# A change to a kernel

A Trainium2 kernel in raw Bass. Each change is traced through the code before it is run; then its result is given, and at the end why.

## The inputs

From the reference program:

~~~python
kernel_name = 'mk_early_fusion_d1_tok_img256_r4_aef951'
~~~

The reference program's inputs, by name, type and shape:

~~~text
x: float32 [4, 64, 56, 56]
txt: float32 [4, 77, 64]
L0_tok_W1: float32 [576, 64]
L0_tok_b1: float32 [64]
L0_tok_W2: float32 [64, 576]
L0_tok_b2: float32 [576]
L0_tok_W3: float32 [576, 64]
L0_tok_b3: float32 [64]
L0_attn_W_Q: float32 [64, 64]
L0_attn_W_V: float32 [64, 64]
L0_attn_W_O: float32 [64, 64]
L0_ffn_gate_w: float32 [64, 8]
L0_ffn_gate_b: float32 [8]
L0_ffn_W1: float32 [8, 64, 128]
L0_ffn_b1: float32 [8, 128]
L0_ffn_W2: float32 [8, 128, 64]
L0_ffn_b2: float32 [8, 64]
~~~

## The kernel

This version passes the check below. Parts that the changes do not touch are left out, as marked.

~~~python
from contextlib import ExitStack
import numpy as np
import concourse.bass as bass
from concourse import mybir
ALU = mybir.AluOpType
ACT = mybir.ActivationFunctionType
AX = mybir.AxisListType
F32 = mybir.dt.float32
F32R = mybir.dt.float32r
B, C, HW, TXT = 4, 64, 56, 77
PW = HW + 2
SEQ = HW * HW + TXT
TP = 2 * HW
UR = 8
UN = UR * HW
UT = UN // TP
UPI = HW // UR
UNITS = B * UPI
TI = UPI * UT
TT = TI + 1
NT = B * TT
NU = NT // UT
XA_IMG = 3424
XH_IMG = 3368
STEP = UR * PW
CHUNKS = 5
E, HID = 8, 128
LEVELS = 3
EPS_LN, EPS_L2, EPS_VAR = 1e-5, 1e-8, 1e-6
SCALE = 1.0 / 8.0
PSTEPS = UNITS
# ... lines 32 to 45 left out
STARTS, HAAR = haar_rows()
NSEG = len(STARTS)
NF = NSEG - 1
NV = NF + 1
NSUM = TT + NF
def rho_schedule():
    low, out = 1e-9, []
    while low < 1 - 1e-7:
        r = 2 / (1 + low)
        out.append(r)
        low = 1 - (1 - r * low) ** 2
    return out + [1.0] * (PSTEPS - len(out))
SMALL = {}
TABLE = {}
# ... lines 60 to 64 left out
NSMALL = _at
# ... lines 66 to 71 left out
NTABLE = _at
WORK = 5008 + NTABLE
def make_tables():
    f = np.float32
    small = np.zeros((128, NSMALL), f)
    def put(arr, spans, name, value):
        a, b = spans[name]
        value = np.asarray(value, f).reshape(len(value), -1)
        arr[:value.shape[0], a:b] = value
# ... lines 81 to 83 left out
    put(small, SMALL, "rho", np.tile(np.array(rho_schedule())[None], (128, 1)))
    put(small, SMALL, "basis", HAAR @ HAAR.T)
    put(small, SMALL, "ones", np.ones((128, C)))
    put(small, SMALL, "rank", np.tile(np.arange(E, 0, -1)[None], (128, 1)))
# ... lines 88 to 121 left out
    return small, table, seg_rows.reshape(NSEG, TT * TP)
def is_zero(m):
    return isinstance(m, int) and m == 0
def build(nc, pair, txt, tok_w1, tok_b1, tok_w2, tok_b2, tok_w3, tok_b3, wq, wq_t, wv, wo_t,
          gate_w, gate_b, ffn_w1, ffn_b1, ffn_w2, ffn_b2, small, table, seg_rows, out):
    ctx = ExitStack()
    with ctx:
        def sb(name, cols, dt=F32):
            return ctx.enter_context(nc.sbuf_tensor(name, [128, cols], dt))
        def sem(name):
            return ctx.enter_context(nc.semaphore(name))
# ... lines 133 to 144 left out
        ps = ctx.enter_context(nc.psum_tensor("ps", [128, 8, 512], F32))
        def sm(name, rows=128):
            a, b = SMALL[name]
            return small_sb[0:rows, a:b]
        tb0 = WORK - NTABLE
        def tab(name, rows=TP):
            a, b = TABLE[name]
            return work[0:rows, tb0 + a:tb0 + b]
        def grid(ap, inner):
            return ap.rearrange("p (t c) -> p t c", c=inner)
        ident = sm("ident")
# ... lines 156 to 170 left out
        qkvh, qkvl = wts[:, 0:256], wts[:, 256:512]
# ... lines 172 to 186 left out
        qkv = [grid(work[0:TP, 512 + i * 768:512 + (i + 1) * 768], 192) for i in range(2)]
        prod = grid(work[0:TP, 2048:2816], 192)
        mcos = work[0:TP, 2816:3328].rearrange("p (t g d) -> p t g d", g=4, d=32)
        msin = work[0:TP, 3328:3840].rearrange("p (t g d) -> p t g d", g=4, d=32)
        rot = [work[0:TP, 3840 + i * 512:3840 + (i + 1) * 512] for i in range(2)]
        unit_n = nrm[0:TP, 3 * NT:3 * NT + 64]
        root_u = [unit_n[:, i * 8:(i + 1) * 8] for i in range(2)]
        inv_u = [unit_n[:, 16 + i * 8:24 + i * 8] for i in range(2)]
        tmp_u = unit_n[:, 32:40]
        dots_u = [unit_n[:, 40 + i * 12:52 + i * 12].rearrange("p (t c) -> p t c", c=3) for i in range(2)]
        segw = [work[0:TP, 4864 + i * 72:4864 + (i + 1) * 72] for i in range(2)]
        assert 5008 <= tb0
        tok_hl = [stack[0:TP, i * 512:(i + 1) * 512] for i in range(2)]
        tok_t = [stack[:, 1024 + i * UN:1024 + (i + 1) * UN] for i in range(2)]
        inv = nrm[0:TP, 0:2 * NT]
        dot_qk = nrm[0:TP, 2 * NT:3 * NT]
        NR = TT * B * NV
# ... lines 204 to 236 left out
        carry_rows = nc.dram_tensor("carry_rows", [B, TT, C], F32, kind="Internal").ap()
# ... lines 238 to 250 left out
        def tiles(buf, start, n, inner=C):
            return grid(buf[:, bass.ds(start * inner, n * inner)], inner)
        def window(buf, lo, hi, off):
            return buf[lo:hi, bass.ds(off, STEP)].rearrange("p (r w) -> p r w", w=PW)[:, :, 0:HW]
        def tile_major(buf, width):
            return buf.rearrange("p (t c) -> p t c", c=width)
        def spread(ap, n):
            return ap.unsqueeze(2).to_broadcast([ap.shape[0], ap.shape[1], n])
        def rope_table(name, r, text):
            if text:
                return tab(name)[:, TI * 32:TT * 32].unsqueeze(1).unsqueeze(1).to_broadcast([TP, UT, 4, 32])
            return tab(name)[:, bass.ds(r * 32, UT * 32)].rearrange("p (t d) -> p t d", d=32).unsqueeze(2)\
                .to_broadcast([TP, UT, 4, 32])
        def rows_of(buf, j, text):
            if text:
                return tiles(buf[0:TP, :], B * TI, B)
            return buf[0:TP, 0:B * TI * C].rearrange("p (b t c) -> p b t c", b=B, c=C)[:, :, bass.ds(j, 1), :]\
                .rearrange("p b o c -> p b (o c)")
        @block.sync
        def _(sp):
# ... lines 271 to 292 left out
            sp.dma_start(work[:, tb0:tb0 + NTABLE], table).then_inc(s["d_table"], 16)
            sp.wait_ge(s["q_xn"], NU)
            sp.dma_start(segr, seg_rows).then_inc(s["d_segr"], 16)
            sp.wait_ge(s["f_carry"], 1)
# ... lines 297 to 300 left out
            sp.dma_start(crow[:, 0:B * TI * C].rearrange("o (b k) -> o b k", b=B),
                         carry_rows[:, 0:TI, :].rearrange("(o b) t c -> o b (t c)", o=1)).then_inc(s["d_carry"], 16)
            sp.dma_start(crow[:, B * TI * C:NT * C].rearrange("o (b c) -> o b c", b=B),
                         carry_rows[:, TI:TT, :].rearrange("(o b) t c -> o b (t c)", o=1)).then_inc(s["d_carry"], 16)
            sp.wait_ge(s["y_h"], TT)
            sp.wait_ge(s["y_ps"], TT)
# ... lines 307 to 311 left out
            with sp.Fori(0, UNITS) as m:
# ... lines 313 to 315 left out
                sp.dma_start(dst, tiles(h[0:TP, :], m * UT, UT)).then_inc(s["d_out"], 16)
            sp.wait_ge(s["e_out"], NU)
            for b in range(B):
                k = B * TI + b
                sp.dma_start(out[b, HW * HW:SEQ, :], h[0:TXT, k * C:(k + 1) * C]).then_inc(s["d_out"], 16)
            sp.wait_ge(s["d_out"], 16 * (UNITS + B))
        def wait(eng, name, value):
            if not (isinstance(value, int) and value <= 0):
                eng.wait_ge(s[name], value)
        def pipeline(eng, body, units, lead, lag):
            first = lag + 3 + (lag + 3) % 2
            pairs = (units - lead - first) // 2
            end = first + 2 * pairs
            for i in range(-lead, first):
                body(i, i % 2, lambda u: 0 <= u < units)
            with eng.Fori(first // 2, end // 2) as j:
                body(2 * j, 0, lambda u: True)
                body(2 * j + 1, 1, lambda u: True)
            for i in range(end, units + lag):
                body(i, i % 2, lambda u: 0 <= u < units)
        def tile_stats(eng, k):
            return eng.bn_stats(bn[:, bass.ds(k * 6, 6)], h[0:TP, bass.ds(k * C, C)])
        def norm_stats(eng, name, step0):
            count = [step0]
            def then(ins):
                count[0] += 1
                ins.then_inc(s[name], 1)
                eng.wait_ge(s[name], count[0])
# ... lines 344 to 349 left out
            then(eng.scalar_tensor_tensor(out=vare, in0=rstd, scalar=C / 4.0, in1=vare, op0=ALU.mult, op1=ALU.add))
            eng.tensor_scalar(vare, vare, 1.0 / C, EPS_LN, ALU.mult, ALU.add).then_inc(s[name], 1)
            eng.wait_ge(s[name + "_root"], 1)
            count[0] += 1
# ... lines 354 to 359 left out
        def _(pe):
            def conv(off, last=False):
                n = 0
                for w in (w1h, w1l):
                    for tap in range(9):
                        mm = pe.matmul(ps[:, 0, 0:UN], w[:, tap * 128:(tap + 1) * 128],
                                       window(xh, 0, 128, off + (tap // 3) * PW + tap % 3),
                                       start=(n == 0), stop=(n == 17))
                        n += 1
                mm.then_inc(s["h1_ps"], 1)
# ... lines 370 to 376 left out
            pe.wait_ge(s["p_chain"], 1)
            pe.transpose(ps[0:1, 7, 64:128], rowsum, ident[0:C, 0:C]).then_inc(s["p_init"], 1)
            pe.wait_ge(s["p_chain"], 2)
            pe.matmul(ps[0:C, 7, 128:129], sm("ones", 1)[:, 0:C], rowmax[0:1, :], start=True, stop=True)\
              .then_inc(s["p_init"], 1)
            def unit(n, last):
# ... lines 383 to 389 left out
                if not last:
                    b = (n + 1) // UPI
                    pe.wait_ge(s["x_hi"], b + 1)
                    pe.wait_ge(s["x_lo"], b + 1)
                    conv((n + 1) * STEP + b * (XH_IMG - UPI * STEP))
                pe.wait_ge(s["r_ready"], n + 1)
                pe.matmul(ps[:, 7, 128:192], xtx, resid, start=True, stop=True)
# ... lines 397 to 399 left out
                for t in range(UT):
                    for k in range(CHUNKS):
                        mm = pe.matmul(ps[0:TP, 6, t * C:(t + 1) * C],
                                       gated[:, k * UN + t * TP:k * UN + (t + 1) * TP],
                                       w3_sb[:, k * C:(k + 1) * C], start=(k == 0), stop=(k == CHUNKS - 1))
                mm.then_inc(s["o_ps"], 1)
            with pe.Fori(0, UNITS - 1) as n:
                unit(n, False)
            unit(UNITS - 1, True)
            pe.wait_ge(s["x_ready"], UNITS + 1)
            pe.matmul(ps[:, 0, 0:C], sm("dup_i", C), a_in, start=True, stop=True)
            pe.matmul(ps[:, 0, C:2 * C], sm("dup_i", C), xt, start=True, stop=True)
            pe.matmul(ps[:, 0, 2 * C:3 * C], wv_sb, wo_sb, start=True, stop=True)
            pe.matmul(ps[:, 0, 3 * C:4 * C], wv_sb, wo_sb, start=True, stop=True).then_inc(s["w_ps"], 1)
            def attention(i, p, live):
                q = 1 - p
                if live(i + 1):
                    m = i + 1
                    wait(pe, "q_lo", m + 1)
                    wait(pe, "q_t", m - 1)
                    for t in range(UT):
                        mm = pe.transpose(ps[:, 1 + q, t * TP:(t + 1) * TP],
                                          tok_hl[q][:, t * 128:(t + 1) * 128].bitcast(F32), ident[0:TP, 0:TP])
                    mm.then_inc(s["q_tps"], 1)
                if live(i - 2):
                    m = i - 2
                    text = isinstance(m, int) and m == NU - 1
                    wait(pe, "q_rot", m + 1)
                    wait(pe, "q_segw", m + 1)
                    wait(pe, "q_racc", m - 1)
                    for t in range(UT):
                        o = ps[:, 5 + 2 * p, t * 18:(t + 1) * 18] if text else ps[:, 5 + 2 * p, 0:18]
                        mm = pe.matmul(o, rot[p][:, t * 128:(t + 1) * 128], segw[p][:, t * 18:(t + 1) * 18],
                                       start=(text or t == 0), stop=(text or t == UT - 1))
                    mm.then_inc(s["q_rsum"], 1)
                if live(i - 1):
                    m = i - 1
                    text = isinstance(m, int) and m == NU - 1
                    r = TI if text else m % UPI * UT
                    wait(pe, "q_sb", m + 1)
                    wait(pe, "q_vacc", m - 1)
                    for t in range(UT):
                        j = r if text else r + t
                        o = ps[0:C, 6 * p, t * NSUM:(t + 1) * NSUM] if text else ps[0:C, 6 * p, 0:NSUM]
                        mm = pe.matmul(o, qkv[q][:, t, 128:192], tab("sums")[:, bass.ds(j * NSUM, NSUM)],
                                       start=(text or t == 0), stop=(text or t == UT - 1))
                    mm.then_inc(s["q_vsum"], 1)
                if live(i + 1):
                    m = i + 1
                    wait(pe, "q_t", m + 1)
                    if is_zero(m):
                        pe.wait_ge(s["w_ready"], 1)
                    wait(pe, "q_sb", m)
                    for t in range(UT):
                        for n, w in enumerate((qkvh, qkvl)):
                            mm = pe.matmul(ps[0:TP, 3 + t // 2, t % 2 * 256:t % 2 * 256 + 256],
                                           tok_t[q][:, t * TP:(t + 1) * TP], w, start=(n == 0), stop=(n == 1))
                    mm.then_inc(s["q_ps"], 1)
            pe.wait_ge(s["d_table"], 16)
            pipeline(pe, attention, NU, 2, 3)
            pe.wait_ge(s["q_racc"], NU)
            pe.wait_ge(s["q_vacc"], NU)
            pe.matmul(ps[0:C, 0, 0:72], ident[:, C:128], seg_q[:, :], start=True, stop=True)\
              .then_inc(s["f_ps"], 1)
            pe.wait_ge(s["f_sb"], 1)
            for b in range(B):
                mm = pe.matmul(ps[0:NSEG, 1, b * NSEG:(b + 1) * NSEG], seg_q[0:C, b * 18:b * 18 + NSEG],
                               ks0[:, b * 18 + NSEG:(b + 1) * 18], start=True, stop=True)
            mm.then_inc(s["f_ps"], 1)
            pe.wait_ge(s["f_sb"], 2)
            for b in range(B):
                mm = pe.matmul(ps[0:NSEG, 2, b * NSEG:(b + 1) * NSEG], qk9[:, b * NSEG:(b + 1) * NSEG],
                               sm("basis", NSEG), start=True, stop=True)
            mm.then_inc(s["f_ps"], 1)
            pe.wait_ge(s["f_sb"], 3)
            for b in range(B):
# ... lines 476 to 478 left out
            for b in range(B):
                mm = pe.transpose(ps[0:TT, 3, b * C:(b + 1) * C], seg_v[0:C, b * NSUM:b * NSUM + TT], ident[0:C, 0:C])
            mm.then_inc(s["f_ps"], 1)
            pe.wait_ge(s["f_vsb"], 1)
            for b in range(B):
                mm = pe.matmul(ps[0:B * NF, 4, b * C:(b + 1) * C], vpick[:, b * 32:(b + 1) * 32], ident[0:C, 0:C],
                               start=True, stop=True)
            mm.then_inc(s["f_ps"], 1)
# ... lines 487 to 494 left out
            def attend(i, p, live):
                q = 1 - p
                if live(i + 1):
                    wait(pe, "y_dwr", i + 2)
                    wait(pe, "y_dwt", i)
                    pe.transpose(ps[0:B * NF, q, 0:TP], dwr[q], ident[0:TP, 0:TP]).then_inc(s["y_dps"], 1)
                if live(i):
                    text = isinstance(i, int) and i == TI
                    wait(pe, "y_sum", i - 1)
                    v = (tiles(vals[0:TP + 1, :], B * TI, B) if text else
                         vals[0:TP + 1, 0:B * TI * C].rearrange("p (b t c) -> p b t c", b=B, c=C)
                         [:, :, bass.ds(i, 1), :].rearrange("p b o c -> p b (o c)"))
                    pe.matmul(ps[0:TP, 2 + p, 0:256], tab("prefix", TP + 1), v, start=True, stop=True)
                    wait(pe, "y_dwt", i + 1)
                    pe.matmul(ps[0:TP, 4 + p, 0:256], dwT[p], vseg, start=True, stop=True).then_inc(s["y_ps"], 1)
# ... lines 510 to 556 left out
            def hidden(m, e):
                pe.matmul(ps[:, e % 4, 0:UN], ew1h[:, e * HID:(e + 1) * HID], all_t[:, bass.ds(m * UN, UN)],
                          start=True, stop=False)
                pe.matmul(ps[:, e % 4, 0:UN], ew1l[:, e * HID:(e + 1) * HID], all_t[:, bass.ds(m * UN, UN)],
                          start=False, stop=True).then_inc(s["e_h"], 1)
            def experts(m, first, last):
                for e in range(E):
                    if e < E - 2:
                        hidden(m, e + 2)
                    elif not last:
                        hidden(m + 1, e + 2 - E)
                    if e % 4 == 0 and not first:
                        pe.wait_ge(s["e_used"], 2 * m + e // 4 - 1)
                    pe.wait_ge(s["e_g"], E * m + e + 1)
# ... lines 571 to 578 left out
            experts(0, True, False)
            with pe.Fori(1, NU - 1) as m:
                experts(m, False, False)
            experts(NU - 1, False, True)
        @block.scalar
        def _(act):
            def round_image(b):
                act.wait_ge(d_img[b], 16)
                act.activation(xh[0:C, b * XH_IMG:b * XH_IMG + PW * PW],
                               xa[0:C, b * XA_IMG + PW:b * XA_IMG + PW + PW * PW], ACT.Copy).then_inc(s["x_hi"], 1)
            def hidden_layer(n):
                act.wait_ge(s["h1_ps"], n + 1)
                act.activation(hid, ps[:, 0, 0:UN], ACT.Relu, bias=b1_sb).then_inc(s["h1_relu"], 1)
            def gates_of(n):
                for k in range(CHUNKS):
                    act.wait_ge(s["s_ps"], CHUNKS * n + k + 1)
                    act.activation(gates[:, k * UN:(k + 1) * UN], ps[:, 1 + k, 0:UN], ACT.Sigmoid,
                                   bias=b2_sb[:, k:k + 1]).then_inc(s["s_sig"], 1)
            act.wait_ge(s["d_small"], 16)
            act.activation(tiny, sm("two_i")[:, 0:1], ACT.Sigmoid)
            round_image(0)
            act.wait_ge(s["d_tokw"], 128)
            hidden_layer(0)
            for b in range(B):
                gates_of(b * UPI)
                hidden_layer(b * UPI + 1)
                if b + 1 < B:
                    round_image(b + 1)
                with act.Fori(b * UPI + 1, (b + 1) * UPI - (b == B - 1)) as n:
                    gates_of(n)
                    hidden_layer(n + 1)
            gates_of(UNITS - 1)
            act.wait_ge(s["ln1"], 7)
            act.activation(rstd, vare, ACT.Sqrt).then_inc(s["ln1_root"], 1)
            def attention(i, p, live):
                q = 1 - p
                if live(i - 1):
                    wait(act, "q_dots", i)
                    wait(act, "q_invs", i - 2)
                    act.activation(root_u[q].rearrange("p (t c) -> p t c", c=2), dots_u[q][:, :, 0:2], ACT.Sqrt)\
                       .then_inc(s["q_root"], 1)
                if live(i + 1):
                    m = i + 1
                    wait(act, "q_tps", m + 1)
                    wait(act, "q_ps", m - 1)
                    act.activation(tok_t[q], ps[:, 1 + q, 0:UN], ACT.Copy).then_inc(s["q_t"], 1)
                if live(i):
                    wait(act, "q_sb", i + 1)
                    wait(act, "q_dots", i)
                    act.activation(prod[:, :, 0:128], qkv[p][:, :, 0:128], ACT.Square).then_inc(s["q_sq"], 1)
                if live(i + 2):
                    m = i + 2
                    wait(act, "q_xn", m + 1)
                    wait(act, "q_tps", m - 1)
                    act.activation(tile_major(tok_hl[p], 128)[:, :, 0:C], tile_major(xn[p], C), ACT.Copy)\
                       .then_inc(s["q_hi"], 1)
                if live(i + 1):
                    m = i + 1
                    ps_u = ps[0:TP, 3:5, :].rearrange("p b (t c) -> p b t c", c=256)
                    wait(act, "q_ps", m + 1)
                    wait(act, "q_vsum", m - 1)
                    wait(act, "q_rot", m - 1)
                    act.activation(qkv[q].rearrange("p (b t) c -> p b t c", b=2), ps_u[:, :, :, 0:192], ACT.Copy)
                    act.activation(vals[0:TP, bass.ds(m * UT * C, UT * C)].rearrange("p (b t c) -> p b t c", b=2, c=C),
                                   ps_u[:, :, :, 128:192], ACT.Copy).then_inc(s["q_sb"], 1)
            pipeline(act, attention, NU, 2, 3)
            act.wait_ge(s["f_pow"], 1)
            act.activation(mean3, mean2, ACT.Sqrt).then_inc(s["f_pow"], 1)
            act.wait_ge(s["f_exp"], 1)
            act.activation(ex, dev, ACT.Exp).then_inc(s["f_exp"], 1)
            act.wait_ge(s["f_dw"], 1)
            def attend(i, p, live):
                q = 1 - p
                if live(i + 1):
                    wait(act, "y_dps", i + 2)
                    wait(act, "y_ps", i)
                    act.activation(dwT[q], ps[0:B * NF, q, 0:TP], ACT.Copy).then_inc(s["y_dwt"], 1)
                if live(i + 2):
                    wait(act, "y_dps", i + 1)
                    act.activation(dwr[p], dwt[:, bass.ds((i + 2) * 32, 32)], ACT.Copy).then_inc(s["y_dwr"], 1)
            pipeline(act, attend, TT, 2, 2)
            act.wait_ge(s["ln2"], 7)
            act.activation(rstd, vare, ACT.Sqrt).then_inc(s["ln2_root"], 1)
            def route(i, p, live):
                q = 1 - p
                if live(i + 1):
                    wait(act, "g_tps", i + 2)
                    act.activation(all_t[:, bass.ds((i + 1) * UN, UN)], ps[:, q, 0:UN], ACT.Copy)\
                       .then_inc(s["g_t"], 1)
                if live(i + 2):
# ... lines 669 to 672 left out
                if live(i):
                    wait(act, "g_ps", i + 1)
                    wait(act, "g_lps", i - 1)
                    act.activation(logit_s[p], ps[0:E, 2 + p, 0:UN], ACT.Copy).then_inc(s["g_sb"], 1)
            pipeline(act, route, NU, 2, 2)
            act.wait_ge(s["g_exp"], 1)
            act.activation(prob, pick, ACT.Exp).then_inc(s["g_exp"], 1)
            act.activation(tiny, sm("two_i")[:, 0:1], ACT.Gelu)
            act.wait_ge(s["g_bias"], 15)
            with act.Fori(0, NU) as m:
                for e in range(E):
                    act.wait_ge(s["e_h"], E * m + e + 1)
                    act.activation(act_g[e % 4], ps[:, e % 4, 0:UN], ACT.Gelu, bias=eb1_sb[:, e:e + 1])\
                       .then_inc(s["e_g"], 1)
        @block.gpsimd
        def _(pool):
            pool.memset(h[0:TP, B * TI * C:NT * C], 0.0).then_inc(s["z_text"], 1)
            pool.wait_ge(s["z_text"], 1)
            for b in range(1, B):
                pool.wait_ge(s["x_up"], b + 1)
                up = xh[C:128, b * XH_IMG:b * XH_IMG + PW * PW]
                pool.tensor_tensor(up, xa[C:128, b * XA_IMG:b * XA_IMG + PW * PW], up.bitcast(F32),
                                   ALU.subtract).then_inc(s["x_lo"], 1)
            pool.wait_ge(s["x_lo"], B)
            pool.wait_ge(s["d_table"], 16)
            def attention(i, p, live):
                if live(i):
                    text = isinstance(i, int) and i == NU - 1
                    wait(pool, "q_sb", i + 1)
                    wait(pool, "q_dots", i)
                    pool.tensor_tensor(prod[:, :, 128:192], qkv[p][:, :, 0:64], qkv[p][:, :, 64:128], ALU.mult)\
                        .then_inc(s["q_qk"], 1)
                    wait(pool, "q_rot", i)
                    pool.tensor_tensor(mcos, qkv[p][:, :, 0:128].rearrange("p t (g d) -> p t g d", d=32),
                                       rope_table("cos", TI if text else i % UPI * UT, text), ALU.mult)\
                        .then_inc(s["q_cos"], 1)
                if live(i + 2):
                    wait(pool, "q_hi", i + 3)
                    t3 = tile_major(tok_hl[p], 128)
                    pool.tensor_tensor(t3[:, :, C:128], tile_major(xn[p], C), t3[:, :, 0:C].bitcast(F32),
                                       ALU.subtract).then_inc(s["q_lo"], 1)
            pipeline(pool, attention, NU, 2, 3)
            pool.wait_ge(s["f_dw"], 1)
            def attend(i, p, live):
                if live(i):
                    text = isinstance(i, int) and i == TI
                    wait(pool, "y_h", i - 1)
                    pool.tensor_tensor(grid(self_part[p], C), rows_of(vals, i, text),
                                       spread(wdiag[:, bass.ds(i * B, B)], C), ALU.mult).then_inc(s["y_self"], 1)
                    wait(pool, "y_self", i + 1)
                    pool.tensor_tensor(grid(self_part[p], C), grid(self_part[p], C), rows_of(h, i, text), ALU.add)\
                        .then_inc(s["y_self2"], 1)
            pipeline(pool, attend, TT, 2, 2)
            def route(i, p, live):
                if live(i + 2):
                    wait(pool, "g_hi", i + 3)
                    t3 = tile_major(hl2[p], 128)
                    pool.tensor_tensor(t3[:, :, C:128], tile_major(xn[p], C), t3[:, :, 0:C], ALU.subtract)\
                        .then_inc(s["g_lo"], 1)
            pipeline(pool, route, NU, 2, 2)
        @block.vector
        def _(dve):
            dve.wait_ge(s["d_tokw"], 128)
            for n, (hi, lo, raw) in enumerate(((w1h, w1l, w1_raw), (w2h, w2l, w2_raw))):
                dve.tensor_copy(hi, raw).then_inc(s["w_split"], 1)
                dve.wait_ge(s["w_split"], 2 * n + 1)
                dve.tensor_tensor(lo, raw, hi.bitcast(F32), ALU.subtract).then_inc(s["w_split"], 1)
            def split_image(b):
                dve.wait_ge(d_img[b], 16)
                up = xh[C:128, b * XH_IMG:b * XH_IMG + PW * PW]
                src = xa[C:128, b * XA_IMG:b * XA_IMG + PW * PW]
                dve.tensor_copy(up, src).then_inc(s["x_up"], 1)
                if b == 0:
                    dve.wait_ge(s["x_up"], 1)
                    dve.tensor_tensor(up, src, up.bitcast(F32), ALU.subtract).then_inc(s["x_lo"], 1)
            split_image(0)
            def split_hidden(n):
                dve.wait_ge(s["h1_relu"], n + 1)
                dve.tensor_copy(hl, hid).then_inc(s["h1_step"], 1)
                dve.wait_ge(s["h1_step"], n + 1)
                dve.tensor_tensor(hl[C:128, :], hid[C:128, :], hl[C:128, :].bitcast(F32), ALU.subtract)\
                   .then_inc(s["hl_ready"], 1)
            split_hidden(0)
            dve.wait_ge(s["p_init"], 1)
            dve.tensor_reduce(rowsum, ps[0:C, 7, 0:C], AX.X, ALU.add, apply_absolute_value=True)\
               .then_inc(s["p_chain"], 1)
            dve.wait_ge(s["p_init"], 2)
            dve.tensor_reduce(rowmax[0:1, :], ps[0:1, 7, 64:128], AX.X, ALU.max).then_inc(s["p_chain"], 1)
            dve.wait_ge(s["p_init"], 3)
            dve.tensor_scalar(bound, ps[0:C, 7, 128:129], 1e-30, None, ALU.max).then_inc(s["p_chain"], 1)
# ... lines 763 to 767 left out
            def tokenizer(n, last):
                off = n * STEP + (n // UPI) * (XA_IMG - UPI * STEP)
                for k in range(CHUNKS):
# ... lines 771 to 783 left out
                    if k == 1:
# ... lines 785 to 787 left out
                        dve.wait_ge(s["p_chain"], n + 5)
                        dve.tensor_tensor(resid, sm("two_i", C), resid, ALU.subtract).then_inc(s["r_ready"], 1)
                if not last:
                    split_hidden(n + 1)
# ... lines 792 to 796 left out
                dve.tensor_tensor(tiles(h[0:TP, :], n * UT, UT), grid(ps[0:TP, 6, 0:UT * C], C),
                                  b3_sb.unsqueeze(1).to_broadcast([TP, UT, C]), ALU.add).then_inc(s["o_out"], 1)
            def stats_of(n):
                for t in range(UT):
                    tile_stats(dve, n * UT + t)
            for b in range(B):
                tokenizer(b * UPI, False)
                if b:
                    stats_of(b * UPI - 1)
                if b + 1 < B:
                    split_image(b + 1)
                with dve.Fori(b * UPI + 1, (b + 1) * UPI - (b == B - 1)) as n:
                    tokenizer(n, False)
                    stats_of(n - 1)
            tokenizer(UNITS - 1, True)
            stats_of(UNITS - 2)
            dve.wait_ge(s["w_ps"], 1)
            dve.tensor_copy(qkvh, ps[:, 0, 0:256]).then_inc(s["w_hi"], 1)
            dve.wait_ge(s["w_hi"], 1)
            dve.tensor_tensor(qkvl, ps[:, 0, 0:256], qkvh.bitcast(F32), ALU.subtract).then_inc(s["w_ready"], 1)
            dve.wait_ge(s["o_out"], UNITS)
            dve.wait_ge(s["d_txt"], 64)
            stats_of(UNITS - 1)
            for b in range(B - 1):
                tile_stats(dve, B * TI + b)
            tile_stats(dve, NT - 1).then_inc(s["ln_bn"], 1)
            dve.wait_ge(s["ln_bn"], 1)
            norm_stats(dve, "ln1", 0)
            dve.wait_ge(s["d_table"], 16)
            def centre(m, p, step, taken):
                wait(dve, taken, m - 1)
                dve.tensor_tensor(grid(xn[p], C), tiles(h[0:TP, :], m * UT, UT), spread(mean[:, bass.ds(m * UT, UT)], C),
                                  ALU.subtract).then_inc(s[step], 1)
            def scale(m, p, step, ready):
                wait(dve, step, m + 1)
                dve.tensor_tensor(grid(xn[p], C), grid(xn[p], C), spread(rstd[:, bass.ds(m * UT, UT)], C),
                                  ALU.mult).then_inc(s[ready], 1)
            def attention(i, p, live):
                q = 1 - p
                def refine(n):
                    if not live(i - 1):
                        return
                    m = i - 1
                    r0, r1, r2 = root_u[q], inv_u[q], tmp_u
                    if n:
                        wait(dve, "q_small", 6 * m + n)
                    if n == 0:
                        wait(dve, "q_root", m + 1)
                        ins = dve.tensor_scalar(r2, r0, 1e-18, None, ALU.add)
                    elif n == 1 or n == 5:
                        ins = dve.reciprocal(r1, r2)
                    elif n == 2:
                        ins = dve.tensor_tensor(r2.rearrange("p (t c) -> p t c", c=2), dots_u[q][:, :, 0:2],
                                                r1.rearrange("p (t c) -> p t c", c=2), ALU.mult)
                    elif n == 3:
                        ins = dve.tensor_tensor(r2, r2, r0, ALU.add)
                    else:
                        ins = dve.tensor_scalar(r2, r2, 0.5, EPS_L2, ALU.mult, ALU.add)
                    ins.then_inc(s["q_small"], 1)
                refine(0)
                if live(i + 2):
                    centre(i + 2, p, "q_cen", "q_lo")
                refine(1)
                text = isinstance(i, int) and i == NU - 1
                if live(i):
                    wait(dve, "q_sb", i + 1)
                    wait(dve, "q_rot", i)
                    dve.tensor_tensor(msin, qkv[p][:, :, 0:128].rearrange("p t (g d) -> p t g d", d=32),
                                      rope_table("sin", TI if text else i % UPI * UT, text), ALU.mult)\
                       .then_inc(s["q_sin"], 1)
                refine(2)
                if live(i + 2):
                    scale(i + 2, p, "q_cen", "q_xn")
                refine(3)
                if live(i):
                    wait(dve, "q_sq", i + 1)
                    wait(dve, "q_qk", i + 1)
                    dve.tensor_reduce(dots_u[p], prod.rearrange("p t (g c) -> p t g c", c=C), AX.X,
                                      ALU.add).then_inc(s["q_dots"], 1)
                refine(4)
                ro = rot[p].rearrange("p (t q g d) -> p t q g d", q=2, g=2, d=32)
                mc = mcos.rearrange("p t (q g) d -> p t q g d", g=2)
                ms = msin.rearrange("p t (q g) d -> p t q g d", g=2)
                if live(i):
                    wait(dve, "q_cos", i + 1)
                    wait(dve, "q_sin", i + 1)
                    wait(dve, "q_rsum", i - 1)
                    dve.tensor_tensor(ro[:, :, :, 0], mc[:, :, :, 0], ms[:, :, :, 1], ALU.subtract)
                refine(5)
                if live(i):
                    dve.tensor_tensor(ro[:, :, :, 1], ms[:, :, :, 0], mc[:, :, :, 1], ALU.add)\
                       .then_inc(s["q_rot"], 1)
                for m, name, used, sums, src, w in (
                        (i - 3, "q_racc", "q_rsum", seg_q[:, :], ps[:, 5 + 2 * q], 18),
                        (i - 2, "q_vacc", "q_vsum", seg_v[0:C, :], ps[0:C, 6 * q], NSUM)):
                    if live(m):
                        wait(dve, used, m + 1)
                        wait(dve, name, m)
                        last = isinstance(m, int) and m == NU - 1
                        dst = sums if last else sums[:, bass.ds(m // UPI * w, w)]
                        dve.tensor_tensor(dst, dst, src[:, 0:B * w] if last else src[:, 0:w], ALU.add)\
                           .then_inc(s[name], 1)
                if live(i - 1):
                    m = i - 1
                    last = isinstance(m, int) and m == NU - 1
                    wait(dve, "q_small", 6 * m + 6)
                    wait(dve, "q_rsum", m - 1)
                    if last:
                        ind = tab("seg")[:, TI * NSEG:TT * NSEG].unsqueeze(1).unsqueeze(1)\
                            .to_broadcast([TP, UT, 2, NSEG])
                    else:
                        ind = tab("seg")[:, bass.ds(m % UPI * UT * NSEG, UT * NSEG)]\
                            .rearrange("p (t g) -> p t g", g=NSEG).unsqueeze(2).to_broadcast([TP, UT, 2, NSEG])
                    dve.tensor_tensor(segw[q].rearrange("p (t q g) -> p t q g", q=2, g=NSEG), ind,
                                      inv_u[q].rearrange("p (t c) -> p t c", c=2).unsqueeze(3)
                                      .to_broadcast([TP, UT, 2, NSEG]), ALU.mult).then_inc(s["q_segw"], 1)
                    dve.tensor_copy(inv[:, bass.ds(m * UT * 2, UT * 2)], inv_u[q])
                    dve.tensor_copy(dot_qk[:, bass.ds(m * UT, UT)], dots_u[q][:, :, 2]).then_inc(s["q_invs"], 1)
            dve.memset(seg_q[:, :], 0.0)
            dve.memset(seg_v[:, :], 0.0).then_inc(s["f_dve"], 1)
            dve.wait_ge(s["f_dve"], 1)
            pipeline(dve, attention, NU, 2, 3)
            dve.memset(vpick, 0.0).then_inc(s["f_dve"], 1)
            dve.wait_ge(s["q_racc"], NU)
            dve.wait_ge(s["q_vacc"], NU)
            dve.wait_ge(s["f_dve"], 2)
            for b in range(B):
                ins = dve.tensor_copy(vpick[:, b * 32 + b * NF:b * 32 + (b + 1) * NF],
                                      seg_v[0:C, b * NSUM + TT:(b + 1) * NSUM])
            ins.then_inc(s["f_vsb"], 1)
            for n, (dst, src) in enumerate(((ks0, ps[0:C, 0, 0:72]), (qk9, ps[0:NSEG, 1, 0:B * NSEG]),
                                            (bq9, ps[0:NSEG, 2, 0:B * NSEG]))):
                dve.wait_ge(s["f_ps"], n + 1)
                dve.tensor_copy(dst, src).then_inc(s["f_sb"], 1)
            dve.wait_ge(s["f_ps"], 4)
            dve.tensor_scalar(far9, ps[0:NSEG, 0, 0:B * NF], SCALE, None, ALU.mult).then_inc(s["f_sb"], 1)
# ... lines 933 to 937 left out
            def then(ins):
                step[0] += 1
                ins.then_inc(s["f_dve"], 1)
                dve.wait_ge(s["f_dve"], step[0])
            v4 = val.rearrange("p (t b j) -> p t b j", b=B, j=NV)
            d3 = dot_qk
            i3 = inv.rearrange("p (t c) -> p t c", c=2)
            then(dve.tensor_tensor(mean1, i3[:, :, 0], i3[:, :, 1], ALU.mult))
            then(dve.scalar_tensor_tensor(out=mean2, in0=d3, scalar=SCALE, in1=mean1, op0=ALU.mult, op1=ALU.mult))
            dve.tensor_copy(v4[:, 0:TI, :, NF], mean2[:, 0:B * TI].rearrange("p (b t) -> p t b", b=B))
            dve.tensor_copy(v4[:, TI, :, NF], mean2[:, B * TI:NT])
            dve.wait_ge(s["f_far"], 1)
            dve.tensor_copy(v4[:, 0:16, :, 0:NF],
# ... lines 951 to 953 left out
            def rows(ap):
                return ap.rearrange("p (t b j) -> p t b j", b=B, j=NV)
            def flat(ap):
                return ap.rearrange("p (n j) -> p n j", j=NV)
            def per_pos(name, width):
                return tab(name).rearrange("p (t j) -> p t j", j=width).unsqueeze(2).to_broadcast([TP, TT, B, width])
            def per_row(ap):
                return ap.unsqueeze(2).to_broadcast([TP, NT, NV])
            def by_pos(ap):
                return ap.rearrange("p (t b) -> p t b", b=B)
# ... lines 964 to 966 left out
            then(dve.tensor_tensor(rows(sqv), v4, per_pos("count", NV), ALU.mult))
            then(dve.tensor_reduce(mean1, flat(sqv), AX.X, ALU.add))
            then(dve.tensor_tensor(by_pos(mean1), by_pos(mean1), inv_n, ALU.mult))
            then(dve.tensor_tensor(flat(dev), flat(val), per_row(mean1), ALU.subtract))
# ... lines 971 to 983 left out
            then(dve.tensor_reduce(mean1, flat(dev), AX.X, ALU.max))
            dve.tensor_tensor(flat(dev), flat(dev), per_row(mean1), ALU.subtract).then_inc(s["f_exp"], 1)
            dve.wait_ge(s["f_exp"], 2)
            then(dve.tensor_tensor(rows(sqv), rows(ex), per_pos("count", NV), ALU.mult))
# ... lines 988 to 996 left out
            dve.tensor_tensor(d4, d4, per_pos("before", NF), ALU.mult).then_inc(s["f_dw"], 1)
            def attend(i, p, live):
                if live(i):
                    text = isinstance(i, int) and i == TI
                    wait(dve, "y_ps", i + 1)
                    wait(dve, "y_h", i - 1)
                    dve.tensor_tensor(grid(far_part[p], C), grid(ps[0:TP, 2 + p, 0:256], C),
                                      spread(wown[:, bass.ds(i * B, B)], C), ALU.mult).then_inc(s["y_far"], 1)
                    wait(dve, "y_far", i + 1)
                    dve.tensor_tensor(far_part[p], far_part[p], ps[0:TP, 4 + p, 0:256], ALU.add).then_inc(s["y_sum"], 1)
                    wait(dve, "y_sum", i + 1)
                    wait(dve, "y_self2", i + 1)
                    dve.tensor_tensor(rows_of(h, i, text), grid(far_part[p], C), grid(self_part[p], C), ALU.add)\
                       .then_inc(s["y_h"], 1)
                if live(i - 2):
                    if not live(i):
                        wait(dve, "y_h", i - 1)
                    for b in range(B):
                        tile_stats(dve, b * TI + i - 2)
            pipeline(dve, attend, TI, 2, 2)
            dve.wait_ge(s["y_h"], TI)
            attend(TI, TI % 2, lambda u: u == TI)
            dve.wait_ge(s["y_h"], TT)
# ... lines 1020 to 1027 left out
            dve.wait_ge(s["g_whi"], 1)
            dve.tensor_tensor(ew1l, ew1_raw, ew1h.bitcast(F32), ALU.subtract).then_inc(s["g_ew"], 1)
            dve.tensor_tensor(gwl, gw_raw, gwh.bitcast(F32), ALU.subtract).then_inc(s["g_w"], 1)
            dve.wait_ge(s["g_w"], 1)
            def read_logits(m, p):
                dve.wait_ge(s["g_lps"], m + 1)
                dve.tensor_tensor(tiles(logit, m * UT, UT, E), grid(ps[0:TP, 4 + p, 0:UT * E], E),
                                  gb_sb.unsqueeze(1).to_broadcast([TP, UT, E]), ALU.add).then_inc(s["g_logit"], 1)
            def route(i, p, live):
                if live(i + 2):
                    centre(i + 2, p, "g_cen", "g_lo")
                if live(i - 2):
                    read_logits(i - 2, p)
                if live(i + 2):
                    scale(i + 2, p, "g_cen", "g_xn")
            pipeline(dve, route, NU, 2, 2)
            gstep = [0]
            def then2(ins):
                gstep[0] += 1
                ins.then_inc(s["g_dve"], 1)
                dve.wait_ge(s["g_dve"], gstep[0])
            def g3(ap):
                return grid(ap, E)
            def each(ap):
                return spread(ap, E)
            dve.wait_ge(s["g_logit"], NU)
            then2(dve.tensor_reduce(gtop, g3(logit), AX.X, ALU.max))
            dve.tensor_tensor(g3(pick), g3(logit), each(gtop), ALU.subtract).then_inc(s["g_exp"], 1)
            dve.wait_ge(s["g_exp"], 2)
            then2(dve.tensor_reduce(gsum, g3(prob), AX.X, ALU.add))
# ... lines 1058 to 1078 left out
            for g in range(15):
                n = min(8, NT - 8 * g)
                dve.wait_ge(s["g_bps"], g + 1)
                hg = h[0:TP, g * 512:g * 512 + n * C]
                dve.tensor_tensor(hg, hg, ps[0:TP, g % 4, 0:n * C], ALU.add).then_inc(s["g_bias"], 1)
            dve.wait_ge(s["g_bias"], 15)
            wy4 = wy.rearrange("p (t e c) -> p t e c", e=E, c=C)
            with dve.Fori(0, NU) as m:
# ... lines 1087 to 1095 left out
                hm = h[0:TP, bass.ds(m * UT * C, UT * C)]
                dve.tensor_tensor(hm, hm, wsum, ALU.add).then_inc(s["e_out"], 1)
_INS = ["pair", "txt", "tok_w1", "tok_b1", "tok_w2", "tok_b2", "tok_w3", "tok_b3", "wq", "wq_t", "wv", "wo_t",
        "gate_w", "gate_b", "ffn_w1", "ffn_b1", "ffn_w2", "ffn_b2", "small", "table", "seg_rows"]
def kernel(**inputs):
# ... lines 1101 to 1137 left out
    data = {
        "pair": pair, "txt": inputs["txt"], "tok_w1": w1, "tok_b1": _np.concatenate([b1, b1])[:, None],
        "tok_w2": w2, "tok_b2": b2.reshape(128, CHUNKS), "tok_w3": w3.reshape(128, CHUNKS * C),
        "tok_b3": _np.tile(_np.asarray(inputs["L0_tok_b3"])[None], (TP, 1)),
        "wq": inputs["L0_attn_W_Q"], "wq_t": _np.concatenate([_np.asarray(inputs["L0_attn_W_Q"]).T] * 2, 1),
        "wv": _np.concatenate([wv, wv], 1), "wo_t": _np.asarray(inputs["L0_attn_W_O"]).T,
        "gate_w": _np.concatenate([gw, gw], 0), "gate_b": _np.tile(_np.asarray(inputs["L0_ffn_gate_b"])[None], (TP, 1)),
# ... lines 1145 to 1150 left out
    for name in _INS:
        a = _np.ascontiguousarray(data[name])
        arrays[f"in_{name}_dram"] = a
        args.append(nc.dram_tensor(f"in_{name}_dram", a.shape, _mybir.dt.from_np(a.dtype), kind="ExternalInput").ap())
    args.append(nc.dram_tensor("out_0_dram", (B, SEQ, C), _mybir.dt.from_np(_np.dtype("float32")),
# ... lines 1156 to 1160 left out
~~~

## The check

Each version is built for the chip and then run in the instruction-level simulator with its race detector on. The run must end, and the outputs must be finite and agree with the reference within bounds. A version can fail by a data race, a semaphore race, a deadlock, NaN or inf, wrong values, a read of memory that it has not written, or a refusal by the build. The simulator fills memory that was never written with NaN and refuses most reads of bytes that still belong to an earlier tile.

## Change 1, to the kernel above

~~~diff
--- before.py
+++ after.py
@@ -415,12 +415,15 @@
                 q = 1 - p
                 if live(i + 1):
                     m = i + 1
-                    wait(pe, "q_lo", m + 1)
-                    wait(pe, "q_t", m - 1)
+                    wait(pe, "q_t", m + 1)
+                    if is_zero(m):
+                        pe.wait_ge(s["w_ready"], 1)
+                    wait(pe, "q_sb", m)
                     for t in range(UT):
-                        mm = pe.transpose(ps[:, 1 + q, t * TP:(t + 1) * TP],
-                                          tok_hl[q][:, t * 128:(t + 1) * 128].bitcast(F32), ident[0:TP, 0:TP])
-                    mm.then_inc(s["q_tps"], 1)
+                        for n, w in enumerate((qkvh, qkvl)):
+                            mm = pe.matmul(ps[0:TP, 3 + t // 2, t % 2 * 256:t % 2 * 256 + 256],
+                                           tok_t[q][:, t * TP:(t + 1) * TP], w, start=(n == 0), stop=(n == 1))
+                    mm.then_inc(s["q_ps"], 1)
                 if live(i - 2):
                     m = i - 2
                     text = isinstance(m, int) and m == NU - 1
@@ -444,17 +447,14 @@
                         mm = pe.matmul(o, qkv[q][:, t, 128:192], tab("sums")[:, bass.ds(j * NSUM, NSUM)],
                                        start=(text or t == 0), stop=(text or t == UT - 1))
                     mm.then_inc(s["q_vsum"], 1)
-                if live(i + 1):
-                    m = i + 1
-                    wait(pe, "q_t", m + 1)
-                    if is_zero(m):
-                        pe.wait_ge(s["w_ready"], 1)
-                    wait(pe, "q_sb", m)
+                if live(i + 2):
+                    m = i + 2
+                    wait(pe, "q_lo", m + 1)
+                    wait(pe, "q_t", m - 1)
                     for t in range(UT):
-                        for n, w in enumerate((qkvh, qkvl)):
-                            mm = pe.matmul(ps[0:TP, 3 + t // 2, t % 2 * 256:t % 2 * 256 + 256],
-                                           tok_t[q][:, t * TP:(t + 1) * TP], w, start=(n == 0), stop=(n == 1))
-                    mm.then_inc(s["q_ps"], 1)
+                        mm = pe.transpose(ps[:, 1 + p, t * TP:(t + 1) * TP],
+                                          tok_hl[p][:, t * 128:(t + 1) * 128].bitcast(F32), ident[0:TP, 0:TP])
+                    mm.then_inc(s["q_tps"], 1)
             pe.wait_ge(s["d_table"], 16)
             pipeline(pe, attention, NU, 2, 3)
             pe.wait_ge(s["q_racc"], NU)
@@ -612,11 +612,6 @@
             act.activation(rstd, vare, ACT.Sqrt).then_inc(s["ln1_root"], 1)
             def attention(i, p, live):
                 q = 1 - p
-                if live(i - 1):
-                    wait(act, "q_dots", i)
-                    wait(act, "q_invs", i - 2)
-                    act.activation(root_u[q].rearrange("p (t c) -> p t c", c=2), dots_u[q][:, :, 0:2], ACT.Sqrt)\
-                       .then_inc(s["q_root"], 1)
                 if live(i + 1):
                     m = i + 1
                     wait(act, "q_tps", m + 1)
@@ -632,6 +627,11 @@
                     wait(act, "q_tps", m - 1)
                     act.activation(tile_major(tok_hl[p], 128)[:, :, 0:C], tile_major(xn[p], C), ACT.Copy)\
                        .then_inc(s["q_hi"], 1)
+                if live(i - 1):
+                    wait(act, "q_dots", i)
+                    wait(act, "q_invs", i - 2)
+                    act.activation(root_u[q].rearrange("p (t c) -> p t c", c=2), dots_u[q][:, :, 0:2], ACT.Sqrt)\
+                       .then_inc(s["q_root"], 1)
                 if live(i + 1):
                     m = i + 1
                     ps_u = ps[0:TP, 3:5, :].rearrange("p b (t c) -> p b t c", c=256)
@@ -702,15 +702,16 @@
                     wait(pool, "q_dots", i)
                     pool.tensor_tensor(prod[:, :, 128:192], qkv[p][:, :, 0:64], qkv[p][:, :, 64:128], ALU.mult)\
                         .then_inc(s["q_qk"], 1)
-                    wait(pool, "q_rot", i)
-                    pool.tensor_tensor(mcos, qkv[p][:, :, 0:128].rearrange("p t (g d) -> p t g d", d=32),
-                                       rope_table("cos", TI if text else i % UPI * UT, text), ALU.mult)\
-                        .then_inc(s["q_cos"], 1)
                 if live(i + 2):
                     wait(pool, "q_hi", i + 3)
                     t3 = tile_major(tok_hl[p], 128)
                     pool.tensor_tensor(t3[:, :, C:128], tile_major(xn[p], C), t3[:, :, 0:C].bitcast(F32),
                                        ALU.subtract).then_inc(s["q_lo"], 1)
+                if live(i):
+                    wait(pool, "q_rot", i)
+                    pool.tensor_tensor(mcos, qkv[p][:, :, 0:128].rearrange("p t (g d) -> p t g d", d=32),
+                                       rope_table("cos", TI if text else i % UPI * UT, text), ALU.mult)\
+                        .then_inc(s["q_cos"], 1)
             pipeline(pool, attention, NU, 2, 3)
             pool.wait_ge(s["f_dw"], 1)
             def attend(i, p, live):
@@ -853,9 +854,11 @@
                     else:
                         ins = dve.tensor_scalar(r2, r2, 0.5, EPS_L2, ALU.mult, ALU.add)
                     ins.then_inc(s["q_small"], 1)
+                if live(i + 2):
+                    centre(i + 2, p, "q_cen", "q_lo")
                 refine(0)
                 if live(i + 2):
-                    centre(i + 2, p, "q_cen", "q_lo")
+                    scale(i + 2, p, "q_cen", "q_xn")
                 refine(1)
                 text = isinstance(i, int) and i == NU - 1
                 if live(i):
@@ -865,15 +868,12 @@
                                       rope_table("sin", TI if text else i % UPI * UT, text), ALU.mult)\
                        .then_inc(s["q_sin"], 1)
                 refine(2)
-                if live(i + 2):
-                    scale(i + 2, p, "q_cen", "q_xn")
-                refine(3)
                 if live(i):
                     wait(dve, "q_sq", i + 1)
                     wait(dve, "q_qk", i + 1)
                     dve.tensor_reduce(dots_u[p], prod.rearrange("p t (g c) -> p t g c", c=C), AX.X,
                                       ALU.add).then_inc(s["q_dots"], 1)
-                refine(4)
+                refine(3)
                 ro = rot[p].rearrange("p (t q g d) -> p t q g d", q=2, g=2, d=32)
                 mc = mcos.rearrange("p t (q g) d -> p t q g d", g=2)
                 ms = msin.rearrange("p t (q g) d -> p t q g d", g=2)
@@ -882,10 +882,11 @@
                     wait(dve, "q_sin", i + 1)
                     wait(dve, "q_rsum", i - 1)
                     dve.tensor_tensor(ro[:, :, :, 0], mc[:, :, :, 0], ms[:, :, :, 1], ALU.subtract)
-                refine(5)
+                refine(4)
                 if live(i):
                     dve.tensor_tensor(ro[:, :, :, 1], ms[:, :, :, 0], mc[:, :, :, 1], ALU.add)\
                        .then_inc(s["q_rot"], 1)
+                refine(5)
                 for m, name, used, sums, src, w in (
                         (i - 3, "q_racc", "q_rsum", seg_q[:, :], ps[:, 5 + 2 * q], 18),
                         (i - 2, "q_vacc", "q_vsum", seg_v[0:C, :], ps[0:C, 6 * q], NSUM)):
~~~

### Trace

1. The diff in order.
 - PE `attention`: the qkv matmuls of unit i+1 (banks 3 and 4, `q_t`, `w_ready`, `q_sb`, `q_ps`) move to the front. The transposes move to the end, now for unit i+2 into bank `1 + p` from `tok_hl[p]` (`q_lo`, `q_t`, `q_tps`).
 - ACT: the Sqrt of unit i-1 (`root_u[q]`, `dots_u[q]`, `q_root`) moves from first place to after the `q_hi` copy of unit i+2.
 - Pool: `mcos` (`q_rot`, `q_cos`) moves behind the `q_lo` subtract.
 - DVE: `centre(i + 2)` goes before `refine(0)`, and `scale(i + 2)` goes between `refine(0)` and `refine(1)`. `refine(3)`, `refine(4)` and `refine(5)` each shift position (`q_cen`, `q_xn`, `q_small`, `q_dots`, `q_rot`).

2. Constants: UT = 448/112 = 4, UNITS = 28, TI = 28, TT = 29, NT = 116, NU = 29. `pipeline(.., NU, 2, 3)` has first = 6, pairs = (29-2-6)//2 = 10 and end = 26. So i = -2..5 is unrolled, 6..25 looped and 26..31 unrolled. In the loop i+2 reaches at most 27, so every unit is live.

3. PE transposes: do parity and bank still match the reader? Unit i+2 has parity p, so bank 1+p and `tok_hl[p]` fit. ACT reads unit i+1 from `ps[:, 1 + q, 0:UN]` one trip later. `wait(pe, "q_t", m - 1)` says that unit m-2 has left the bank. At i=-2 unit 0 is transposed after `q_lo` 1, and the last is unit 28 at i=26. All 29 are covered once.

4. PE qkv matmuls: unit 0 runs at i=-1 with m=0 an int, so `w_ready` is still waited for. `wait(pe, "q_sb", m)` holds banks 3 and 4 until unit m-1 has been copied out. Bank 0 is first used by vsum of unit 0 at i=1, later on the same queue than the `w_ready` wait. No bank conflict appears.

5. ACT at trip i, in the new order, with its waits: `q_t` for i+1 (`q_tps` i+2, `q_ps` i); Square i (`q_sb` i+1, `q_dots` i); `q_hi` for i+2 (`q_xn` i+3, `q_tps` i+1); Sqrt i-1 (`q_dots` i, `q_invs` i-2); `q_sb` for i+1. The Trainium skill's PSUM page states that the ScalarE and VectorE queues are strict FIFO, so Sqrt cannot pass the `q_hi` copy.

6. DVE at trip i, new order: centre i+2 (`q_lo` i+1); `refine(0)` of m = i-1, which has `wait(dve, "q_root", m + 1)`, that is `q_root` i; then scale i+2, which increments `q_xn`. Does that close a cycle with step 5? Early trips by hand:
 - i=-2: `live(i - 1)` is false, so `refine(0)` returns. Scale of unit 0 gives `q_xn` 1. ACT's copy waits for 1 and passes.
 - i=-1: `q_xn` becomes 2; ACT waits for 2.
 - i=0: `live(-1)` is still false. `centre(2)` needs `q_lo` 1, which Pool gives. `q_xn` becomes 3 and ACT waits for 3.
 - i=1: `live(0)` is true. DVE issues `centre(3)` (`q_lo` 2 is met), then waits for `q_root` 1. Only the ACT Sqrt increments `q_root`, and its first instance is in ACT's trip i=1. There ACT first meets `wait(act, "q_xn", m + 1)` with m=3, so `q_xn` 4. The increment to 4 is `scale(3, ..)`, behind DVE's blocked `refine(0)`.
 
 ACT waits for DVE and DVE waits for ACT, with `q_xn` = 3 and `q_root` = 0. No other line increments either semaphore in this phase.

7. Would the order before the change have avoided this? There Sqrt was first in ACT's trip, needing `q_dots` 1 from DVE's trip 0, so `q_root` 1 came before the `q_xn` 4 wait. Both moves together, Sqrt behind the copy and scale behind `refine(0)`, make the cycle.

8. Can an earlier failure occur before trip 1? Trip 0 on DVE needs `q_sb` 1: PE's qkv of unit 0 at i=-1 needs `q_t` 1, ACT's at i=-1, which needs `q_tps` 1 from PE's i=-2. These are met. Dots of unit 0 need `q_sq` and `q_qk`, both reachable. `ro` of unit 0 needs `q_cos` 1, behind Pool's `q_lo` 3, which needs `q_hi` 3 and thus `q_xn` 3. All are met.

9. Other moves: `refine` still counts 6 per unit on `q_small`, and segw waits `6 * m + 6`. `dots_u[p]` and `dots_u[q]` stay separate. `mcos` is rewritten only after `q_rot` i. No race shows there.

10. Forecast: ACT and DVE should lock at i=1 on every schedule, on `q_xn` 4 against `q_root` 1. Of the left-out parts, `tokenizer`, `unit` and the first `norm_stats` precede this and have no bearing on it. A hang is met first.

Verdict before the run: it deadlocks (chance of passing: 2 in 100).

### Result

The version deadlocked.

~~~text
DeadlockException: Deadlock detected!
simulate(): machine quiescent with 10 timeline(s) still parked — deadlock:
  Core 0: ACT waits for DVE, DVE waits for ACT.
  The program has branches, so an instruction said to be still to come may never run.
  Core 0: ACT is stuck at I-1603 (EventSemaphore, just before kernel.py:628): q_xn (Sem144) is 3 and must be >= 4. DVE I-3208 (TensorTensor, kernel.py:833) would add 1, but comes 1 instruction after I-3206, where DVE is stuck; 7 more instructions would add to it.
  Core 0: DVE is stuck at I-3206 (TensorScalarPtr, kernel.py:846): q_root (Sem154) is 0 and must be >= 1. ACT I-1606 (Activation, kernel.py:633) would add 1, but comes 2 instructions after I-1603, where ACT is stuck; 10 more instructions would add to it.
  Core 0: PL is stuck at I-2064 (TensorTensor, kernel.py:708): q_hi (Sem145) is 3 and must be >= 4. ACT I-1604 (Activation, kernel.py:628) would add 1, but comes 1 instruction after I-1603, where ACT is stuck; 7 more instructions would add to it.
  Core 0: SP is stuck at I-78 (DMACopy, kernel.py:295): q_xn (Sem144) is 3 and must be >= 29. DVE I-3208 (TensorTensor, kernel.py:833) would add 1, but comes 1 instruction after I-3206, where DVE is stuck; 7 more instr
~~~

## Trying a fix

Step 6 found it: ACT, parked at `q_xn` 3 of 4, is the `q_hi` copy of unit 3; DVE, parked at `q_root` 0 of 1, is `refine(0)` of unit 0. `scale` must precede that wait; moving it keeps the later Sqrt.

~~~diff
--- before.py
+++ after.py
@@ -857,7 +857,7 @@
                 if live(i + 2):
                     centre(i + 2, p, "q_cen", "q_lo")
-                refine(0)
                 if live(i + 2):
                     scale(i + 2, p, "q_cen", "q_xn")
+                refine(0)
                 refine(1)
                 text = isinstance(i, int) and i == NU - 1
~~~

At trip i `scale` now needs only `q_cen` and the centring's `q_lo` i+1, from Pool's trip i-2, so `q_xn` i+3 no longer depends on `q_root` i. ACT reaches its Sqrt, and the remaining waits point to earlier trips or earlier work. `xn[p]` stays guarded by `q_lo`, and `q_small` still counts six per unit. The main risk is `segr`, whose left-out placement follows the earlier `q_xn` 29. Chance of passing: 90 in 100.

The patched version passed the check.

The pass confirms that with `scale` ahead of `refine(0)` neither engine stalls at trip 1, and that all moved lines run clean in the simulator (not run on a chip). The patch cures the fault and gives up only `refine(0)` ahead of `scale`. "`scale` must precede that wait" is too strong: the Sqrt ahead of ACT's `q_hi` copy would also break the cycle (not run). The `segr` risk was a guess at left-out lines.

## Why change 1 failed

The rule that decides the case comes from the code and the message: an increment that stands behind a wait in its engine's stream cannot come until that wait is met. Before the change DVE also had `refine(0)` ahead of scale, but ACT issued the Sqrt first in its trip, before its `q_xn` wait. The Trainium skill's page on hangs lists unsatisfiable semaphore waits as a cause, so a chip would hang too (not run).

The trace in hindsight. Step 6 decided it. Two steps contain errors. Step 7 says "Both moves together, Sqrt behind the copy and scale behind `refine(0)`, make the cycle"; scale already stood behind `refine(0)`, and even `refine(2)`, before the change. It moved earlier, and by the code the Sqrt move alone makes the cycle. Step 4 says "Bank 0 is first used by vsum of unit 0 at i=1"; with `6 * p` and p=1, unit 0 uses bank 6, and vsum first uses bank 0 for unit 1 at i=2. The conclusion there holds. The failing run stops at trip 1; the later trips that steps 3, 4 and 9 cleared were first tested by the patched version, which passed. No deciding step rested on left-out lines.

To carry over. When an instruction that raises a semaphore is moved behind another wait on its engine, check whether the increment for that wait stands, directly or through waits on further engines, behind a wait for the moved instruction; run the first trip in which every `live` guard involved is true.
